# A change to a kernel

A Trainium2 kernel in raw Bass. Each change is traced through the code before it is run; then its result is given, and at the end why.

## The inputs

From the reference program:

~~~python
kernel_name = 'mk_recurrent_d2_jaxref_r8_d9c046'
~~~

The reference program's inputs, by name, type and shape:

~~~text
L0_attn_x: float32 [4, 1024, 128]
L0_attn_Wq: float32 [128, 128]
L0_attn_bq: float32 [128]
L0_attn_Wk: float32 [128, 128]
L0_attn_bk: float32 [128]
L0_attn_Wv: float32 [128, 128]
L0_attn_bv: float32 [128]
L0_attn_Wo: float32 [128, 128]
L0_attn_bo: float32 [128]
L0_attn_rel_table: float32 [255, 8]
L0_ffn_gate_w: float32 [128, 8]
L0_ffn_gate_b: float32 [8]
L0_ffn_expert_w: float32 [8, 128, 128]
L0_ffn_expert_b: float32 [8, 128]
L1_attn_Wq: float32 [128, 128]
L1_attn_Wk: float32 [128, 128]
L1_attn_Wv: float32 [128, 128]
L1_attn_Wo: float32 [128, 128]
L1_attn_lq1: float32 [8]
L1_attn_lk1: float32 [8]
L1_attn_lq2: float32 [8]
L1_attn_lk2: float32 [8]
L1_ffn_router_w: float32 [8, 128]
L1_ffn_w1: float32 [8, 256, 128]
L1_ffn_b1: float32 [8, 256]
L1_ffn_w2: float32 [8, 128, 256]
L1_ffn_b2: float32 [8, 128]
~~~

## The kernel

This version passes the check below. Parts that the changes do not touch are left out, as marked.

~~~python
import concourse.bass as bass
from concourse import mybir
from collections import namedtuple
from contextlib import ExitStack
import numpy as np
F32 = mybir.dt.float32
BF16 = mybir.dt.bfloat16
ALU = mybir.AluOpType
ACT = mybir.ActivationFunctionType
AX = mybir.AxisListType
P = 128
B, S, D = 4, 1024, 128
T = B * S
# ... lines 14 to 16 left out
H = 16
DH = 8
PAIRS = H // 2
NB = S // P
SLOTS = 6
# ... lines 22 to 25 left out
ROWS = SLOTS * DH
HALF = P // 2
KD = HALF + ROWS
KM = ROWS + 3
MAXLEN = 128
# ... lines 31 to 45 left out
QR = 4
NR = 2
def position_table_rows(rel):
# ... lines 49 to 51 left out
    for a in range(2):
        rows = rel[np.clip(HALF * a + MAXLEN - 1 - v - late, 0, 2 * MAXLEN - 2)].T
        out[HALF * a:HALF * a + ROWS] = np.tile(rows, (SLOTS, 1))
# ... lines 55 to 60 left out
Step = namedtuple("Step", "kind u jb part n k need first last before room", defaults=(None,) * 10)
def block_order(layer, u):
    k = u % NB
    return k if layer == 0 else (NB - 1 - k // 2 if k % 2 == 0 else k // 2)
def is_near(layer, ib, jb):
    return layer == 0 and abs(ib - jb) <= 1
# ... lines 67 to 77 stand in the diff
     "nsub": (4.61, -1.79), "nexp": (3.27, -0.96), "exp": (1.05, 0.77), "av": (3.46, 2.63),
     "out": (3.47, -1.8)},
    {"max": (-0.8, 0.88), "mrow": (-1.23, -3.79), "msplit": (-0.49, -0.06), "exp": (1.26, 0.87),
     "av": (1.88, 0.48), "out": (-1.53, -0)}]
NEAR_BY, STAY = (274, 309), (0.03, 0.4)
class Task:
    def __init__(self, engine, step, cost, after, aim, slot_of=None):
        self.engine, self.step, self.cost, self.after, self.aim, self.slot_of = engine, step, cost, after, aim, slot_of
        self.end, self.open, self.then = None, 0, []
def attention_tasks(layer):
    tasks, aim, far_list = {}, AIM[layer], []
    seen, told = COST["seen"], COST["told"]
    def add(engine, step, cost, after, share=0., aimed=None, slot_of=None):
        at, width = aim[aimed or step.kind]
        key = (engine, step.kind, step.u, step.jb, step.part)
        tasks[key] = Task(engine, step, cost, [(k, t) for k, t in after if k is not None], step.u + at + width * share, slot_of)
        return key
# ... lines 95 to 101 stand in the diff
        ib = block_order(layer, u)
        keys = NB if layer == 0 else ib + 1
        fars = [jb for jb in range(keys) if not is_near(layer, ib, jb)]
        nears = [jb for jb in range(keys) if is_near(layer, ib, jb)]
        loaded = [(last("ocopy", u - QR), COST["q_in"])]
        copies, maxima, taken = {}, [], []
        if layer == 0:
# ... lines 109 to 115 left out
            chain = last("maxt", u - 1)
            for c in range(CH):
                for k, jb in enumerate(nears[1:]):
                    final = jb == nears[-1]
                    chain = add("dve", Step("nmax", u, jb, c, first=k == 0, last=final), COST["nlast" if final else "nmax"],
                                [(copies[jb, c], told), (copies[nears[0], c], told), (chain, 0)], c / 2 + k / 4)
            for i, (jb, c) in enumerate((jb, c) for jb in fars for c in range(2)):
# ... lines 123 to 129 stand in the diff
            for seg, (j0, j1) in enumerate(far_keys(ib)):
                if j1 > j0:
                    g = min(4, 512 // (j1 - j0))
# ... lines 133 to 156 stand in the diff
        for k, jb in enumerate(nears):
            order.insert(min(len(order), 2 + 2 * k), jb)
        values = []
        for k, jb in enumerate(order):
            after = [(last("ocopy", u - 1), told)]
            if jb in fars:
# ... lines 163 to 169 stand in the diff
                    done.setdefault(("first", u), made)
                after.append((far_list[-1] if far_list else None, 0))
            value = add("pe", Step("av", u, jb), COST["av"], after + [(exps[jb, c], told) for c in range(2)], k / len(order))
# ... lines 173 to 175 left out
            done["av", u, jb - ib] = value
# ... lines 177 to 189 left out
def attention_plan(layer):
    tasks = attention_tasks(layer)
    for t in tasks.values():
        for k, _ in t.after:
            tasks[k].then.append(t)
            t.open += 1
    plan = {e: [] for e in ("pe", "act", "dve", "pool", "sp")}
    free, ready = dict.fromkeys(plan, 0), {e: [t for t in tasks.values() if t.engine == e and t.open == 0] for e in plan}
    shape, slots, holder, queue = "rows", [0] * SLOTS2, {}, {"act": [], "dve": []}
# ... lines 199 to 201 left out
    while any(ready.values()):
        choice = None
        for e in plan:
# ... lines 205 to 211 stand in the diff
                    at = max(at, min(idle))
                if t.slot_of and queue[e][0] != t.slot_of:
                    continue
                if e == "pe" and t.step.kind in ("mrow", "oback", "oturn"):
                    if misc_held:
                        continue
                    at = max(at, misc_free)
# ... lines 219 to 225 stand in the diff
                    choice = at, t
        at, t = choice
# ... lines 228 to 239 stand in the diff
                queue["dve" if it.kind in ("max", "maxt") else "act"].append(key)
                it = it._replace(n=n)
            misc_held |= it.kind in ("mrow", "oback", "oturn")
        t.end = free[e] = at + cost
        if t.slot_of:
# ... lines 245 to 251 stand in the diff
        for v in t.then:
            v.open -= 1
            if v.open == 0:
                ready[v.engine].append(v)
    return numbered(layer, plan)
def numbered(layer, plan):
    made, users, count = {}, [None] * SLOTS2, {"dve": 0, "act": 0, "far": 0, "misc": 0, "av": 0}
    firsts, lasts = {}, {}
    for e in ("pe", "dve"):
        for it in plan[e]:
            firsts.setdefault((e, it.kind, it.u), it)
            lasts[e, it.kind, it.u] = it
    for n, it in enumerate(x for x in plan["pool"] if x.kind == "nsub"):
        made["nsub", it.u, it.jb, it.part] = n
    for n, it in enumerate(x for x in plan["act"] if x.kind == "nexp"):
        made["nexp", it.u, it.jb, it.part] = n
    def total(kind, u, jb=None):
        return max(v for k, v in made.items() if k[:2] == (kind, u) and jb in (None, k[2]))
# ... lines 270 to 276 stand in the diff
            made[it.kind, it.u, it.jb, it.part] = count[side]
            count[side] += 1
            if it.kind == "exp":
                if it.part == 0:
                    made["far", it.u, it.jb, None] = count["far"]
                    count["far"] += 1
                it = it._replace(need=made["far", it.u, it.jb, None])
        elif it.kind == "av":
            near = is_near(layer, block_order(layer, it.u), it.jb)
            it = it._replace(need=total("nexp" if near else "exp", it.u, it.jb), k=count["av"],
                             n=None if near else made["far", it.u, it.jb, None], **edge)
            made["av", it.u, it.jb, None] = count["av"]
            if not near:
                made["left", it.n] = count["av"]
            count["av"] += 1
        elif it.kind in ("mrow", "oback", "oturn"):
            it = it._replace(k=count["misc"])
            count["misc"] += 1
# ... lines 295 to 308 stand in the diff
            it = it._replace(need=total("av", it.u))
        act.append(it)
    dve = []
    for it in plan["dve"]:
        if it.kind in ("max", "maxt"):
            it = it._replace(k=made[it.kind, it.u, it.jb, it.part], first=firsts["dve", it.kind, it.u] == it,
                             last=lasts["dve", it.kind, it.u] == it)
        elif it.kind == "nmax":
            start = max(0, block_order(0, it.u) - 1)
            it = it._replace(need=max(made["near", it.u, jb, it.part] for jb in ((start, it.jb) if it.first else (it.jb,))))
# ... lines 319 to 330 stand in the diff
        def sb(name, shape, dt=F32):
            return ctx.enter_context(nc.sbuf_tensor(name, shape, dt))
        def sem(name):
            return ctx.enter_context(nc.semaphore(name))
        def dram(name, shape, dt=F32):
            return nc.dram_tensor(name, shape, dt, kind="Internal").ap()
        bank = ctx.enter_context(nc.psum_tensor("bank", [P, 8, 512], F32))
        eye = sb("eye", [P, P])
        eye_b = sb("eye_b", [P, P], BF16)
        mask_b = sb("mask_b", [P, 2, P], BF16)
        rank = sb("rank", [P, GT, E])
        levels = sb("levels", [KD, 2])
        rel_t = sb("rel_t", [KD, YW], BF16)
        col = sb("col", [P, 5])
        bk2 = sb("bk2", [P, 2])
# ... lines 346 to 352 stand in the diff
        lam_s = sb("lam_s", [P, 4])
        w = {}
        for layer in range(2):
            w["o", layer] = sb(f"wo{layer}", [P, P])
        gate_w = [sb("gate_w0", [P, E]), sb("gate_w1", [P, E])]
        out_b = [sb("out_b0", [E, P]), sb("out_b1", [E, P])]
        KS = sb("KS", [P, 2, 2, PAIRS, S], BF16)
        QS = sb("QS", [P, QR, PAIRS, 2, P], BF16)
        QN = sb("QN", [KD, NR, PAIRS, HALF, 2, 2], BF16)
        QP = sb("QP", [KD, NR, HALF, H, 2], BF16)
        VV = sb("VV", [P, 2, NB, 168])
        newton = sb("newton", [P, 8])
# ... lines 365 to 370 stand in the diff
        setup_done = sem("setup_done")
        lam_exp = sem("lam_exp")
        lam_sum = sem("lam_sum")
        setup = ctx.enter_context(ExitStack())
        def setup_sb(name, shape, dt=F32):
            return setup.enter_context(nc.sbuf_tensor(name, shape, dt))
# ... lines 377 to 389 left out
        with nc.Block() as block:
            @block.sync
            def _(sp):
                for dst, src in loads:
                    sp.dma_start(dst, src).then_inc(weights_in, 16)
            @block.gpsimd
            def _(pool):
                pool.memset(QN[:, :, :, :, :, :].bitcast(F32), 0.0)
# ... lines 398 to 409 stand in the diff
            def _(dve):
                dve.memset(KS[:, 0, :, :, :].bitcast(F32), TWO_ONES)
# ... lines 412 to 433 left out
            def _(act):
# ... lines 435 to 458 left out
        def token_stage(layer, x_src, stage):
# ... lines 460 to 462 left out
            v_ones = sem(n + "v_ones")
            def local(name, shape, dt=F32):
                return stage.enter_context(nc.sbuf_tensor(f"{n}{name}", shape, dt))
# ... lines 466 to 489 left out
            x_in, x_free = sem(n + "x_in"), sem(n + "x_free")
            xn_ready, xt_psum, xt_ready = sem(n + "xn_ready"), sem(n + "xt_psum"), sem(n + "xt_ready")
            proj_psum, proj_used = sem(n + "proj_psum"), sem(n + "proj_used")
            f_ready, p1_ready, r_ready, p2_ready = (sem(n + s) for s in ("f_ready", "p1_ready", "r_ready", "p2_ready"))
            parts_ready, v_ready, qk_stored, v_stored = (sem(n + s) for s in ("parts_ready", "v_ready", "qk_stored", "v_stored"))
            logits_psum, c_ready, ct_psum, ct_ready, bias_psum, bias_used = (
                sem(n + s) for s in ("logits_psum", "c_ready", "ct_psum", "ct_ready", "bias_psum", "bias_used"))
            diff_ready, lean_ready = sem(n + "diff_ready"), sem(n + "lean_ready")
            hid_psum, hid_ready = sem(n + "hid_psum"), sem(n + "hid_ready")
            y_psum, y_used = sem(n + "y_psum"), sem(n + "y_used")
            acc_ready, ge_ready, g_ready, g_stored = (sem(n + s) for s in ("acc_ready", "ge_ready", "g_ready", "g_stored"))
            expert_in, proj_in = sem(n + "expert_in"), sem(n + "proj_in")
# ... lines 502 to 531 left out
            with nc.Block() as block:
                @block.gpsimd
                def _(pool):
                    pool.dma_start(X[:, :, :], x_v[0]).then_inc(x_in, 16)
                    pool.memset(VA[:, :, :, VD:VD + 1], 1.0).then_inc(v_ones, 1)
                    def parts(f):
                        pool.wait_ge(p1_ready, f + 1)
                        pool.tensor_tensor(FR[:, 0:streams, :], FQ[:, 0:streams, :], PARTS[:, 0, 0:streams, :],
                                           ALU.subtract).then_inc(r_ready, 1)
                        pool.wait_ge(p2_ready, f + 1)
                        pool.tensor_tensor(PARTS[:, 2, 0:streams, :], FR[:, 0:streams, :], PARTS[:, 1, 0:streams, :],
                                           ALU.subtract).then_inc(parts_ready, 1)
# ... lines 544 to 550 left out
                def _(sp):
                    def store_v(f):
                        sp.wait_ge(v_ready, f + 1)
                        sp.dma_start(v_v[f], VA[:, :, :, :].rearrange("p t h d -> p t (h d)")).then_inc(v_stored, 16)
                    def store_qk(b, c):
                        f, span = 2 * b + c, slice(c * GROUP, (c + 1) * GROUP)
                        sp.wait_ge(parts_ready, f + 1)
                        for s in range(streams):
                            for part, s0, ns, step in (QRUNS if s == 0 else KRUNS):
                                for hh in range(2):
                                    half = PARTS[hh * HALF:(hh + 1) * HALF, part, s, :]
                                    sp.dma_start(qk_dram[s][b][hh, s0:s0 + step * (ns - 1) + 1:step, :, :, span].rearrange("s d p t -> (d p) s t"),
                                                 half[:, None, :].broadcast_to([HALF, ns, GROUP])).then_inc(qk_stored, 16)
                    def store_gate(f):
                        sp.wait_ge(g_ready, f + 1)
                        sp.dma_start(g_v[f], G[:, :, :]).then_inc(g_stored, 16)
                    for name in "qkv":
                        sp.dma_start(w[name, layer][:, :], ins[f"W{name}{layer}"]).then_inc(proj_in, 16)
                    for to, src in expert_loads:
                        sp.dma_start(to, src).then_inc(expert_in, 16)
                    sp.wait_ge(v_ones, 1)
# ... lines 572 to 581 left out
                    sp.wait_ge(v_stored, 16 * GROUPS + 1)
                    sp.wait_ge(qk_stored, 96 * streams * GROUPS + 1)
                    sp.wait_ge(g_stored, 16 * GROUPS + 1)
                @block.scalar
                def _(act):
                    if layer == 0:
                        act.wait_ge(setup_done, 2)
                    def body(kind, f, p, k):
# ... lines 590 to 596 left out
                        if kind == "gate":
# ... lines 598 to 601 left out
                            else:
                                act.activation(GE[:, :, :], ACC[:, p, :, :], ACT.Tanh, scale=0.5)
                                act.activation(HA[:, :, :], ACC[:, p, :, :], ACT.Copy, scale=0.5).then_inc(ge_ready, 1)
                        if kind == "front" and k == 1:
                            act.wait_ge(xt_psum, f + 1)
                            act.activation(XT[:, p, :], bank[:, SMALL, :], ACT.Copy).then_inc(xt_ready, 1)
# ... lines 608 to 617 left out
                        if kind == "front" and k == 3:
                            act.wait_ge(qk_stored, f * 96 * streams + 1)
                            act.wait_ge(f_ready, f + 1)
                            act.activation(PARTS[:, 0, 0:streams, :], FQ[:, 0:streams, :], ACT.Copy).then_inc(p1_ready, 1)
                        if kind == "front" and k == 4 and layer == 1:
                            act.wait_ge(diff_ready, f + 1)
                            act.activation(lean[:, :], MX[:, 2, :], ACT.Tanh, scale=0.5).then_inc(lean_ready, 1)
                        if kind == "front" and k == 6:
                            act.wait_ge(ct_psum, f + 1)
                            act.activation(CT[:, :], bank[0:E, SMALL, :], ACT.Copy).then_inc(ct_ready, 1)
                        if kind == "front" and k == 7:
                            act.wait_ge(r_ready, f + 1)
                            act.activation(PARTS[:, 1, 0:streams, :], FR[:, 0:streams, :], ACT.Copy).then_inc(p2_ready, 1)
# ... lines 631 to 635 left out
                def _(pe):
# ... lines 637 to 703 left out
                def _(dve):
# ... lines 705 to 761 left out
                    def route(f, p):
# ... lines 763 to 773 left out
                        else:
# ... lines 775 to 777 left out
                            dve.tensor_tensor(MX[:, 2, :], MX[:, 1, :], MX[:, 0, :], ALU.subtract).then_inc(diff_ready, 1)
# ... lines 779 to 814 left out
        def attention_stage(layer, x_src, dst, stage):
            plan = attention_plan(layer)
            n = f"a{layer}_"
            def local(name, shape, dt=F32):
                return stage.enter_context(nc.sbuf_tensor(f"{n}{name}", shape, dt))
            EX = local("EX", [P, ER[layer], H, P])
            if layer == 0:
                SN = local("SN", [P, 2, 3, CH, CQ * H * 2])
                MB = local("MB", [P, H, P])
                PN = local("PN", [P, CQ * H * 2])
                PM = local("PM", [P, H, P])
            else:
                M3 = local("M3", [P, H, 3])
                ON = local("ON", [P, H, 2 * DH])
                OD = local("OD", [P, PAIRS, 2 * DH])
                OQ = local("OQ", [P, PAIRS, 2 * DH])
                SS = local("SS", [P, PAIRS])
                RS = local("RS", [P, PAIRS])
# ... lines 833 to 839 stand in the diff
            OT = local("OT", [P, P])
            XG = local("XG", [P, 2, 2, P])
            XO = local("XO", [P, 2, P])
            kv_in = [sem(n + f"kv_in{i}") for i in range(2)]
            q_in = [sem(n + f"q_in{i}") for i in range(QR)]
            m_in = [sem(n + f"m_in{i}") for i in range(QR)]
            max_psum, max_used = sem(n + "max_psum"), sem(n + "max_used")
            perm_done, pm_ready = sem(n + "perm_done"), sem(n + "pm_ready")
            m_ready, m_psum, m_split = sem(n + "m_ready"), sem(n + "m_psum"), sem(n + "m_split")
            act_psum, act_done, av_done = sem(n + "act_psum"), sem(n + "act_done"), sem(n + "av_done")
            nsub_done, nexp_done, m_copied = sem(n + "nsub_done"), sem(n + "nexp_done"), sem(n + "m_copied")
            o_copied, ob_psum, o_normed, ot_psum, ot_ready, s_psum = (
# ... lines 852 to 857 stand in the diff
            VD = DH * (1 + layer)
            VH = H if layer == 0 else PAIRS
# ... lines 860 to 864 left out
            AV, MISC = 2 * SLOTS2, 2 * SLOTS2 + 1
# ... lines 866 to 869 left out
            def near(u, jb):
# ... lines 871 to 877 left out
            def as_banks(a, half):
                return a[:, 8 * half:8 * half + 8, :].rearrange("p (k hh) i -> p hh k i", hh=2)
# ... lines 880 to 898 left out
            def far_scores(pe, it, rows):
# ... lines 900 to 906 left out
                if masked:
                    for hh in range(2):
                        last = pe.matmul(bank[:, 2 * it.n + hh, :].rearrange("p (h i) -> p h i", h=4), eye_b[:, :],
                                         mask_b[:, 1:2, :].broadcast_to([P, 4, P]), start=False, stop=True,
                                         skip_group_check=True)
                return last
            def row_scores(pe, it):
                seg, p0, g, j0, width = it.part
                for k in range(g):
                    for hh in range(2):
                        rows = slice(hh * HALF, hh * HALF + ROWS)
# ... lines 918 to 920 left out
                if seg == 0:
                    for hh in range(2):
                        last = pe.matmul(bank[:, 2 * it.n + hh, :].rearrange("p (h j) -> p h j", h=4), eye_b[:, :],
                                         mask_b[:, 0:1, :].broadcast_to([P, 4, P]), start=False, stop=True,
                                         skip_group_check=True)
                return last
            with nc.Block() as block:
                @block.sync
                def _(sp):
                    def load_q(u):
                        r, i0 = u % QR, block_of(u) * P
                        for half in range(2):
                            for hh in range(2):
                                if layer == 0 or hh == half:
                                    src = qk_dram[0][u // NB][hh].rearrange("s d p t -> (s d) p t")
                                    sp.dma_start(QS[half * HALF:half * HALF + ROWS, r, :, hh, :], src[:, :, i0:i0 + P]).then_inc(q_in[r], 16)
                    def load_kv(b):
# ... lines 938 to 942 left out
                        sp.dma_start(VV[:, b % 2, :, 0:VH * (VD + 1)], v_v[b]).then_inc(kv_in[b % 2], 16)
# ... lines 944 to 948 left out
                    for it in plan["sp"]:
                        u = it.u
                        if it.kind == "msplit":
                            sp.wait_ge(m_split, u + 1)
                            for hh in range(2):
                                for k in range(3):
# ... lines 955 to 960 stand in the diff
                                load_q(u + QR)
                            if u % NB == NB - 1 and u // NB + 2 < B:
                                load_kv(u // NB + 2)
                        if it.kind == "final":
                            sp.wait_ge(final_done, u + 1)
                            if layer == 0:
                                sp.dma_start(dst.rearrange("(u p) d -> u p d", p=P)[row_of(u)], XO[:, u % 2, :])\
                                  .then_inc(stored[u % 2], 16)
                            else:
                                natural = dst.rearrange("(u a i) d -> u i a d", a=2, i=HALF)[row_of(u)]
                                sp.dma_start(natural, XO[:, u % 2, :]).then_inc(stored[u % 2], 16)
                    for r in range(2):
                        sp.wait_ge(stored[r], 16 * UNITS // 2)
                @block.gpsimd
                def _(pool):
# ... lines 976 to 983 left out
                    for it in plan["pool"]:
                        u = it.u
                        if it.kind == "perm":
                            r, q = u % NR, u % QR
                            pool.wait_ge(q_in[q], QD * (u // QR + 1))
                            if u >= NR:
                                pool.wait_ge(act_psum, it.need + 1)
                            for a in range(2):
                                rows = slice(a * HALF, a * HALF + ROWS)
                                pool.tensor_copy(QN[rows, r, :, :, a, :], QS[rows, q, :, a, :].rearrange("k p (q b) -> k p q b", b=2))
                                last = pool.tensor_copy(QP[rows, r, :, :, a],
                                                        QS[rows, q, :, :, :].rearrange("k p h (q b) -> k q (p h) b", b=2)[:, :, :, a])
                                if a == 0:
                                    pool.drain()
# ... lines 998 to 1017 stand in the diff
                            pool.tensor_tensor(OD[:, :, :], both[:, :, 0, :], both[:, :, 1, :], ALU.add)
                            pool.drain()
                            pool.tensor_tensor(OQ[:, :, :], OD[:, :, :], OD[:, :, :], ALU.mult)
# ... lines 1021 to 1031 left out
                            pool.tensor_tensor(OF[:, :].rearrange("p (h d) -> p h d", d=VD), OD[:, :, :],
                                              RS[:, :, None].broadcast_to([P, PAIRS, VD]), ALU.mult)\
                               .then_inc(o_normed, 1)
                        elif it.kind == "final" and u + 2 < UNITS:
                            load_xg(u + 2)
                @block.scalar
# ... lines 1038 to 1053 stand in the diff
                            act.activation(as_banks(EX[:, it.need % ER[layer]], part), by_head, ACT.Exp, scale=SCALE).then_inc(act_done, 1)
                        elif kind == "nexp":
                            act.wait_ge(nsub_done, it.need + 1)
                            sn = near_buffer(u, jb)[:, part, :]
                            act.activation(sn, sn, ACT.Exp, scale=SCALE).then_inc(nexp_done, 1)
                        elif kind == "ocopy":
                            act.wait_ge(av_done, it.need + 1)
                            if u:
                                act.wait_ge(ob_psum, u)
# ... lines 1063 to 1071 stand in the diff
                            act.wait_ge(ot_psum, u + 1)
                            act.activation(OT[:, :], bank[:, MISC, 0:P], ACT.Copy).then_inc(ot_ready, 1)
                @block.tensor
                def _(pe):
                    def slot_free(it):
                        if it.before is not None:
                            side, k = it.before
                            pe.wait_ge(max_used if side == "dve" else act_done, k + 1)
                    units, batches = set(), set()
# ... lines 1081 to 1087 stand in the diff
                                batches.add(u // NB)
                                pe.wait_ge(kv_in[u // NB % 2], KVD * (u // NB // 2 + 1))
                            if u not in units:
                                units.add(u)
                                pe.wait_ge(q_in[r], QD * (u // QR + 1))
                        if kind == "max" and layer == 0:
                            far_scores(pe, it, ROWS).then_inc(max_psum, 1)
                        elif kind == "near":
                            pe.wait_ge(perm_done, u + 1)
                            near_scores(pe, it).then_inc(act_psum, 1)
                        elif kind == "max":
                            row_scores(pe, it).then_inc(max_psum, 1)
                        elif kind == "maxt":
                            pe.wait_ge(pm_ready, u + 1)
                            for k in range(8):
                                last = pe.transpose(bank[:, 2 * it.n + k // 4, k % 4 * P:(k % 4 + 1) * P], PM[:, 8 * part + k, :], eye[:, :])
                            last.then_inc(max_psum, 1)
                        elif kind == "mrow":
                            if it.k:
# ... lines 1107 to 1123 stand in the diff
                                pe.wait_ge(nexp_done, it.need + 1)
                            else:
                                pe.wait_ge(act_done, it.need + 1)
                            if it.first and u:
                                pe.wait_ge(o_copied, u)
                            for h in range(H):
# ... lines 1130 to 1138 left out
                        elif kind == "oback":
                            if it.k:
                                pe.wait_ge(misc_used, it.k)
# ... lines 1142 to 1145 left out
                        elif kind == "oturn":
                            if it.k:
                                pe.wait_ge(misc_used, it.k)
                            pe.wait_ge(o_normed, u + 1)
                            pe.transpose(bank[:, MISC, 0:P], OF[:, :], eye[:, :]).then_inc(ot_psum, 1)
# ... lines 1151 to 1158 left out
                def _(dve):
                    fresh = set()
                    for it in plan["dve"]:
                        kind, u, jb, part = it.kind, it.u, it.jb, it.part
                        if kind in ("max", "maxt"):
                            dve.wait_ge(max_psum, it.k + 1)
                            mb = slot_banks(it)
                        if kind == "max" and layer == 0:
# ... lines 1167 to 1171 left out
                            dve.tensor_tensor(pm, mb.rearrange("p hh (k i) -> p hh k i", k=4), pm, ALU.max).then_inc(max_used, 1)
# ... lines 1173 to 1175 left out
                        elif kind == "nmax":
                            dve.wait_ge(act_done, it.need + 1)
                            before = near_buffer(u, jb - 1)[:, part, :] if it.first else PN[:, :]
                            if it.last:
                                dve.tensor_tensor(as_near(PM, part), near_view(near_buffer(u, jb)[:, part, :]), near_view(before), ALU.max)
                            else:
# ... lines 1182 to 1187 stand in the diff
                                dve.drain()
                                dve.sem_inc(m_ready, 1)
                        elif kind == "max":
                            seg, p0, g, j0, width = part
                            if it.first and u >= 2:
                                dve.wait_ge(m_psum, u - 1)
                            segs = 1 + sum(j > i for i, j in far_keys(block_of(u)))
                            target = M[:, u % 2, :] if segs == 1 else M3[:, :, seg]
                            dve.tensor_reduce(target.rearrange("p (hh k) -> p hh k", hh=2)[:, :, p0:p0 + g],
                                              mb[:, :, 0:g * width].rearrange("p hh (k j) -> p hh k j", k=g),
                                              AX.X, ALU.max).then_inc(max_used, 1)
                            if it.last:
                                dve.drain()
                                if segs > 1:
# ... lines 1202 to 1219 stand in the diff
                            dve.reciprocal(RC[:, :], o[:, :, VD])
                            dve.drain()
                            if layer == 0:
                                dve.tensor_tensor(OF[:, :].rearrange("p (h d) -> p h d", d=VD), o[:, :, 0:VD],
                                                  RC[:, :, None].broadcast_to([P, H, VD]), ALU.mult)\
                                   .then_inc(misc_used, 1)
                                dve.drain()
                                dve.sem_inc(o_normed, 1)
                            else:
# ... lines 1229 to 1231 left out
                                dve.tensor_tensor(ON[:, :, :], o[:, :, 0:VD], RC[:, :, None].broadcast_to([P, H, VD]),
                                                  ALU.mult).then_inc(misc_used, 1)
                                dve.drain()
                                dve.sem_inc(on_ready, 1)
                        elif kind == "final":
# ... lines 1237 to 1241 left out
                            dve.tensor_tensor(XO[:, r, :], bank[:, MISC, P:2 * P], XG[:, r, 1, :], ALU.mult)\
                               .then_inc(misc_used, 1)
# ... lines 1244 to 1246 left out
        for layer, (src, dst) in enumerate(((xf, x_mid), (x_mid, out))):
# ... lines 1248 to 1251 left out
def kernel(L0_attn_x, L0_attn_Wq, L0_attn_bq, L0_attn_Wk, L0_attn_bk, L0_attn_Wv, L0_attn_bv, L0_attn_Wo, L0_attn_bo,
# ... lines 1253 to 1257 left out
    def rows(a):
# ... lines 1259 to 1294 left out
~~~

## The check

Each version is built for the chip and then run in the instruction-level simulator with its race detector on. The run must end, and the outputs must be finite and agree with the reference within bounds. A version can fail by a data race, a semaphore race, a deadlock, NaN or inf, wrong values, a read of memory that it has not written, or a refusal by the build. The simulator fills memory that was never written with NaN and refuses most reads of bytes that still belong to an earlier tile.

## Change 1, to the kernel above

~~~diff
--- before.py
+++ after.py
@@ -67,11 +67,12 @@
 def far_keys(ib):
     width = ib * P
     return [(0, width)] if width <= 512 else [(0, 512), (512, width)]
-COST = {"far": 264, "near": 1270, "maxt": 880, "mb": 230, "av": 870, "mrow": 110, "oback": 440, "oturn": 110, "oproj": 430,
-        "mask": 450, "switch": 150, "evict": 1028, "nexp": 1068, "ocopy": 600, "oturned": 277, "mcopy": 277,
+COST = {"far": 264, "near": 1270, "maxt": 880, "mstore": 400, "mb": 700, "av": 870, "mrow": 110, "oback": 440, "oturn": 110, "oproj": 430,
+        "mask": 450, "evict": 1028, "nexp": 1068, "ocopy": 600, "oturned": 277, "mcopy": 277,
         "take": 1221, "nmax": 1225, "nlast": 2100, "split": 1300, "onorm": (613, 1056), "final": 750,
-        "nsub": 2645, "perm": 6480, "orms": 8540, "rows": 4000, "seen": 310, "told": 80, "rows_in": 2100, "q_in": 5700}
-SHAPE = {"max": "rows", "exp": "rows", "mb": "rows", "near": "all", "av": "columns"}
+        "nsub": 2645, "perm": 6480, "orms": 8540, "rows": 4000, "seen": 310, "told": 80, "rows_in": 2100, "mb_in": 4000, "q_in": 5700}
+SHAPE = {"max": "rows", "exp": "rows", "av": "columns"}
+SWITCH = {"rows": {"columns": 115, "all": 120}, "columns": {"rows": 175, "all": 180}, "all": {"rows": 90, "columns": 90}}
 AIM = [
     {"perm": (1.63, -2.74), "near": (-0.45, 0.3), "nmax": (0.36, -1.17), "max": (-0.04, 0.61),
      "maxt": (0.44, 0.13), "mrow": (-1.4, 5.87), "msplit": (-1.46, 1.23), "mb": (-2.61, -1.71),
@@ -95,7 +96,7 @@
     def ring(step, cost, taker, taken, after, share, taker_after=()):
         made = add("pe", step, cost, list(after) + [(k, 0) for k, _ in taker_after if step.kind != "exp"], share)
         return made, add(taker, step, taken, [(made, seen)] + list(taker_after), share, slot_of=made)
-    done, split_by = {}, "dve" if layer == 0 else "pool"
+    done = {}
     def last(name, u):
         return done.get((name, u))
     for u in range(UNITS):
@@ -123,7 +124,7 @@
                 maxima.append(ring(Step("max", u, jb, c), COST["far"], "dve", COST["take"], loaded, i / 12, [(chain, 0)]))
             for c in range(2):
                 taken.append(ring(Step("maxt", u, None, c), COST["maxt"], "dve", COST["take"],
-                                  [(k, told + 60) for _, k in maxima], c / 2, [(last("msplit", u - 2), 0)])[1])
+                                  [(k, told + 60) for _, k in maxima], c / 2, [(last("mrow", u - 2), seen)])[1])
             done["maxt", u] = taken[-1]
         else:
             m = [Step("max", u, ib, (0, p0, 4, ib * P, P)) for p0 in (0, 4)]
@@ -133,24 +134,22 @@
                     m += [Step("max", u, None, (1 + seg, p0, g, j0, j1 - j0)) for p0 in range(0, PAIRS, g)]
             for i, step in enumerate(m):
                 columns = 2 * step.part[2] * step.part[4]
-                cost = columns * 0.258 + (COST["mask"] + COST["switch"] if step.jb == ib else 0)
+                cost = columns * 0.258 + (COST["mask"] + SWITCH["rows"]["all"] if step.jb == ib else 0)
                 taken.append(ring(step, cost, "dve", columns * 1.035 + 160, loaded, i / len(m), [(last("mrow", u - 2), seen)])[1])
         ready = told + 60 + (300 if layer else 0)
         done["mrow", u] = add("pe", Step("mrow", u), COST["mrow"], [(k, ready) for k in taken] + [(last("first", u - 2), 0)])
-        if layer == 0:
-            split = add("dve", Step("msplit", u), COST["split"], [(done["mrow", u], seen)])
-        else:
-            split = add("act", Step("mcopy", u), COST["mcopy"], [(done["mrow", u], seen), (last("msplit", u - 1), told)], aimed="msplit")
-            split = add("pool", Step("msplit", u), COST["split"], [(split, told)])
-        done["msplit", u] = split
-        rows = [(add("sp", Step("msplit", u), COST["rows"], [(split, told)]), COST["rows_in"])]
+        copied = add("act", Step("mcopy", u), COST["mcopy"], [(done["mrow", u], seen), (last("msplit", u - 2), told),
+                                                              (last("mstore", u - 2), COST["rows_in"])], aimed="msplit")
+        done["msplit", u] = add("pool", Step("msplit", u), COST["split"], [(copied, told)])
+        rows = [(add("sp", Step("msplit", u), COST["rows"], [(done["msplit", u], told)]), COST["rows_in"])]
         exps = {}
         if layer == 0:
-            mb = [ring(Step("mb", u, None, c), COST["mb"], "act", COST["evict"], rows, c / 2,
-                       [(k, told) for k in done.get(("nsub", u - 1), [])]) for c in range(2)]
-            done["first", u] = mb[0][0]
+            done["mstore", u] = add("sp", Step("mstore", u), COST["mstore"], [(copied, told), (last("mb", u - 2), COST["mb_in"])],
+                                    aimed="msplit")
+            done["mb", u] = add("sp", Step("mb", u), COST["mb"], [(done["mstore", u], COST["rows_in"])]
+                                + [(k, told) for k in done.get(("nsub", u - 1), [])])
             for i, (jb, c) in enumerate((jb, c) for jb in nears for c in range(CH)):
-                sub = add("pool", Step("nsub", u, jb, c), COST["nsub"], [(k, told) for _, k in mb], i / 6)
+                sub = add("pool", Step("nsub", u, jb, c), COST["nsub"], [(done["mb", u], COST["mb_in"])], i / 6)
                 done.setdefault(("nsub", u), []).append(sub)
                 exps[jb, c] = add("act", Step("nexp", u, jb, c), COST["nexp"], [(sub, told)], i / 6)
         order = list(fars)
@@ -163,7 +162,7 @@
                 g = len(far_list)
                 room = [(far_list[g - ER[layer]], seen)] if g >= ER[layer] else []
                 for c in range(2):
-                    cost = COST["far"] + (COST["mask"] + COST["switch"] if layer == 1 and jb == ib else 0)
+                    cost = COST["far"] + (COST["mask"] + SWITCH["rows"]["all"] if layer == 1 and jb == ib else 0)
                     made, exps[jb, c] = ring(Step("exp", u, jb, c), cost, "act", COST["evict"], rows + [(last("exp", 0), 0)],
                                              k / len(order), room)
                     done["exp", 0] = made
@@ -205,7 +204,7 @@
             open_steps = []
             for t in ready[e]:
                 at = start(t)
-                if e == "pe" and t.step.kind in ("max", "maxt", "near", "mb", "exp"):
+                if e == "pe" and t.step.kind in ("max", "maxt", "near", "exp"):
                     idle = [x for n, x in enumerate(slots) if n not in holder.values()]
                     if not idle:
                         continue
@@ -219,7 +218,7 @@
                 open_steps.append((at, t))
             if open_steps:
                 first = min(at for at, _ in open_steps)
-                stay = [STAY[layer] * (e == "pe" and SHAPE.get(t.step.kind, "turn") == shape) for _, t in open_steps]
+                stay = [STAY[layer] * (e == "pe" and SHAPE.get(t.step.kind, "all") == shape) for _, t in open_steps]
                 aim, at, _, t = min((t.aim - s, at, n, t) for n, ((at, t), s) in enumerate(zip(open_steps, stay))
                                     if at <= first + NEAR_BY[layer])
                 if choice is None or at < choice[0]:
@@ -228,12 +227,12 @@
         e, it = t.engine, t.step
         cost = t.cost
         if e == "pe":
-            wanted = SHAPE.get(it.kind, "turn")
-            cost += COST["switch"] * (wanted != shape)
+            wanted = SHAPE.get(it.kind, "all")
+            cost += SWITCH[shape].get(wanted, 0)
             shape = wanted
             if layer == 1 and it.jb == block_order(1, it.u) and it.kind in ("max", "exp"):
                 shape = "all"
-            if it.kind in ("max", "maxt", "near", "mb", "exp"):
+            if it.kind in ("max", "maxt", "near", "exp"):
                 n = min((x, n) for n, x in enumerate(slots) if n not in holder.values())[1]
                 key = ("pe", it.kind, it.u, it.jb, it.part)
                 holder[key] = n
@@ -245,7 +244,7 @@
             it = it._replace(n=holder.pop(t.slot_of))
             slots[it.n] = t.end + COST["told"]
             queue[e].pop(0)
-        if it.kind in ("mcopy", "onorm") or (e == "dve" and it.kind in ("msplit", "final")):
+        if it.kind in ("mcopy", "onorm") or (e == "dve" and it.kind == "final"):
             misc_held, misc_free = False, t.end + COST["told"]
         plan[e].append(it)
         ready[e].remove(t)
@@ -270,7 +269,7 @@
     pe = []
     for it in plan["pe"]:
         edge = {"first": firsts["pe", it.kind, it.u] == it, "last": lasts["pe", it.kind, it.u] == it}
-        if it.kind in ("max", "maxt", "near", "mb", "exp"):
+        if it.kind in ("max", "maxt", "near", "exp"):
             side = "dve" if it.kind in ("max", "maxt") else "act"
             it = it._replace(k=count[side], before=users[it.n])
             users[it.n] = side, count[side]
@@ -295,14 +294,12 @@
         pe.append(it)
     act = []
     for it in plan["act"]:
-        if it.kind in ("near", "mb", "exp"):
+        if it.kind in ("near", "exp"):
             it = it._replace(k=made[it.kind, it.u, it.jb, it.part])
         if it.kind == "exp":
             it = it._replace(need=made["far", it.u, it.jb, None])
             if it.need >= ER[layer]:
                 it = it._replace(room=made["left", it.need - ER[layer]] + 1)
-        elif it.kind == "mb" and it.u:
-            it = it._replace(room=total("nsub", it.u - 1) + 1)
         elif it.kind == "nexp":
             it = it._replace(need=made["nsub", it.u, it.jb, it.part])
         elif it.kind == "ocopy":
@@ -319,12 +316,11 @@
         dve.append(it)
     pool = []
     for it in plan["pool"]:
-        if it.kind == "nsub":
-            it = it._replace(need=total("mb", it.u))
-        elif it.kind == "perm" and it.u >= NR:
+        if it.kind == "perm" and it.u >= NR:
             it = it._replace(need=total("near", it.u - NR))
         pool.append(it)
-    return {"pe": pe, "act": act, "dve": dve, "pool": pool, "sp": plan["sp"]}
+    sp = [it._replace(room=total("nsub", it.u - 1) + 1) if it.kind == "mb" and it.u else it for it in plan["sp"]]
+    return {"pe": pe, "act": act, "dve": dve, "pool": pool, "sp": sp}
 def build(nc, ins, out):
     ctx = ExitStack()
     with ctx:
@@ -346,7 +342,6 @@
         bv = sb("bv", [P, D])
         bo = sb("bo", [1, D])
         ones_row = sb("ones_row", [1, P])
-        add3 = sb("add3", [P, P], BF16)
         gate_b = sb("gate_b", [P, E])
         lam_in = sb("lam_in", [P, 4, DH])
         lam_w = sb("lam_w", [P, 2, DH])
@@ -365,6 +360,7 @@
         x_mid = dram("x_mid", (T, D))
         g_dram = dram("g_dram", (T, D))
         qk_dram = dram("qk_dram", (3, B, 2, SLOTS, DH, PAIRS, S), BF16)
+        m_dram = dram("m_dram", (2, H * P))
         v_dram = [dram("v_dram0", (T, H * (DH + 1))), dram("v_dram1", (T, PAIRS * (2 * DH + 1)))]
         weights_in = sem("weights_in")
         waited = sem("waited")
@@ -398,12 +394,6 @@
                 pool.memset(QP[:, :, :, :, :].bitcast(F32), 0.0)
                 pool.memset(KS[:, 1, :, :, :].bitcast(F32), TWO_ONES)
                 pool.memset(ones_row[:, :], 1.0)
-                pool.memset(add3[:, :], 1.0)
-                pool.drain()
-                for hh in range(2):
-                    pool.memset(add3[hh * HALF:hh * HALF + 32, :], 0.0)
-                    pool.memset(add3[hh * HALF + 32:hh * HALF + ROWS, :], 0.0)
-                pool.drain()
                 pool.memset(VV[:, :, :, :], 0.0).then_inc(setup_done, 1)
                 pool.drain()
             @block.vector
@@ -833,7 +823,8 @@
                 rms_tmp = local("rms_tmp", [P, PAIRS])
             M = local("M", [P, 2, H])
             MP = local("MP", [H, 2, 3, P], BF16)
-            MR = local("MR", [H, P])
+            MR = local("MR", [H, 2, P])
+            MS = local("MS", [H, P])
             OS = local("OS", [P, 512])
             RC = local("RC", [P, H])
             OF = local("OF", [P, P])
@@ -852,6 +843,7 @@
                 sem(n + s) for s in ("o_copied", "ob_psum", "o_normed", "ot_psum", "ot_ready", "s_psum"))
             misc_used = sem(n + "misc_used")
             on_ready = sem(n + "on_ready")
+            m_stored, mb_in = sem(n + "m_stored"), sem(n + "mb_in")
             xg_in = [sem(n + f"xg_in{i}") for i in range(2)]
             final_done = sem(n + "final_done")
             stored = [sem(n + f"stored{i}") for i in range(2)]
@@ -955,6 +947,17 @@
                                     row = hh * HALF + ROWS + k
                                     sp.dma_start(QS[row:row + 1, u % QR, :, hh, :], MP[hh * PAIRS:(hh + 1) * PAIRS, u % 2, k, :])\
                                       .then_inc(m_in[u % QR], 16)
+                        if it.kind == "mstore":
+                            sp.wait_ge(m_copied, u + 1)
+                            if u >= 2:
+                                sp.wait_ge(mb_in, 16 * (u - 1))
+                            sp.dma_start(m_dram[u % 2].rearrange("(h i) -> h i", h=H), MR[:, u % 2, :]).then_inc(m_stored, 16)
+                        if it.kind == "mb":
+                            sp.wait_ge(m_stored, 16 * (u + 1))
+                            if u:
+                                sp.wait_ge(nsub_done, it.room)
+                            sp.dma_start(MB[:, :, :].rearrange("p h i -> p (h i)"), m_dram[u % 2:u % 2 + 1, :].broadcast_to([P, H * P]))\
+                              .then_inc(mb_in, 16)
                         if it.kind == "ocopy":
                             sp.wait_ge(o_copied, u + 1)
                             if u + QR < UNITS:
@@ -998,20 +1001,20 @@
                             last.then_inc(perm_done, 1)
                             pool.drain()
                         elif it.kind == "nsub":
-                            pool.wait_ge(act_done, it.need + 1)
+                            pool.wait_ge(mb_in, 16 * (u + 1))
                             sn = near_buffer(u, it.jb)[:, it.part, :]
                             pool.tensor_tensor(near_view(sn), near_view(sn), as_near(MB[:, :, :], it.part), ALU.add)\
                                 .then_inc(nsub_done, 1)
                         elif it.kind == "msplit":
                             mp = MP[:, u % 2, :, :]
                             pool.wait_ge(m_copied, u + 1)
-                            pool.tensor_copy(mp[:, 0], MR[:, :])
+                            pool.tensor_copy(mp[:, 0], MR[:, u % 2, :])
                             pool.drain()
-                            pool.tensor_tensor(MR[:, :], MR[:, :], mp[:, 0], ALU.subtract)
+                            pool.tensor_tensor(MS[:, :], MR[:, u % 2, :], mp[:, 0], ALU.subtract)
                             pool.drain()
-                            pool.tensor_copy(mp[:, 1], MR[:, :])
+                            pool.tensor_copy(mp[:, 1], MS[:, :])
                             pool.drain()
-                            pool.tensor_tensor(mp[:, 2], MR[:, :], mp[:, 1], ALU.subtract).then_inc(m_split, 1)
+                            pool.tensor_tensor(mp[:, 2], MS[:, :], mp[:, 1], ALU.subtract).then_inc(m_split, 1)
                         elif it.kind == "orms":
                             pool.wait_ge(on_ready, u + 1)
                             both = ON[:, :, :].rearrange("p (a two) d -> p a two d", two=2)
@@ -1038,16 +1041,12 @@
                 def _(act):
                     for it in plan["act"]:
                         kind, u, jb, part = it.kind, it.u, it.jb, it.part
-                        if kind in ("near", "mb", "exp"):
+                        if kind in ("near", "exp"):
                             act.wait_ge(act_psum, it.k + 1)
                             src = slot_banks(it)
                             by_head = src.rearrange("p hh (k i) -> p hh k i", k=4)
                         if kind == "near":
                             act.activation(near_buffer(u, jb)[:, part, :], src.rearrange("p b c -> p (b c)"), ACT.Copy).then_inc(act_done, 1)
-                        elif kind == "mb":
-                            if it.room:
-                                act.wait_ge(nsub_done, it.room)
-                            act.activation(as_banks(MB, part), by_head, ACT.Copy).then_inc(act_done, 1)
                         elif kind == "exp":
                             if it.room:
                                 act.wait_ge(av_done, it.room)
@@ -1063,9 +1062,11 @@
                             act.activation(OS[:, :], bank[:, AV, :], ACT.Copy).then_inc(o_copied, 1)
                         elif kind == "mcopy":
                             act.wait_ge(m_psum, u + 1)
-                            if u:
-                                act.wait_ge(m_split, u)
-                            act.activation(MR[:, :], bank[0:H, MISC, 0:P], ACT.Copy, scale=-1.0).then_inc(misc_used, 1)
+                            if u >= 2:
+                                act.wait_ge(m_split, u - 1)
+                                if layer == 0:
+                                    act.wait_ge(m_stored, 16 * (u - 1))
+                            act.activation(MR[:, u % 2, :], bank[0:H, MISC, 0:P], ACT.Copy, scale=-1.0).then_inc(misc_used, 1)
                             act.drain()
                             act.sem_inc(m_copied, 1)
                         elif kind == "oturned":
@@ -1081,7 +1082,7 @@
                     for it in plan["pe"]:
                         kind, u, jb, part = it.kind, it.u, it.jb, it.part
                         r = u % QR
-                        if kind in ("max", "maxt", "near", "mb", "exp"):
+                        if kind in ("max", "maxt", "near", "exp"):
                             slot_free(it)
                         if kind in ("max", "near"):
                             if u // NB not in batches:
@@ -1107,17 +1108,8 @@
                                 pe.wait_ge(misc_used, it.k)
                             pe.wait_ge(m_ready, u + 1)
                             pe.transpose(bank[0:H, MISC, 0:P], M[:, u % 2, :], eye[:, :]).then_inc(m_psum, 1)
-                        elif kind == "mb":
+                        elif kind == "exp":
                             pe.wait_ge(m_in[r], 96 * (u // QR + 1))
-                            for k in range(4):
-                                for hh in range(2):
-                                    rows = slice(hh * HALF, hh * HALF + KM)
-                                    last = pe.matmul(bank[:, 2 * it.n + hh, k * P:(k + 1) * P], add3[rows, :],
-                                                     QS[rows, r, 4 * part + k, hh, :], start=k == 0, stop=True, skip_group_check=True)
-                            last.then_inc(act_psum, 1)
-                        elif kind == "exp":
-                            if layer == 1:
-                                pe.wait_ge(m_in[r], 96 * (u // QR + 1))
                             far_scores(pe, it, KM).then_inc(act_psum, 1)
                         elif kind == "av":
                             if near(u, jb):
@@ -1182,6 +1174,8 @@
                                 dve.tensor_tensor(PN[:, :], near_buffer(u, jb)[:, part, :], before, ALU.max)
                             dve.drain()
                         elif kind == "maxt":
+                            if it.first and u >= 2:
+                                dve.wait_ge(m_psum, u - 1)
                             dve.tensor_reduce(M[:, u % 2, :].rearrange("p (hh k) -> p k hh", hh=2)[:, 4 * part:4 * part + 4, :],
                                               mb.rearrange("p b (k hh j) -> p (b k) hh j", k=2, hh=2), AX.X, ALU.max).then_inc(max_used, 1)
                             if it.last:
@@ -1202,18 +1196,6 @@
                                     dve.tensor_reduce(M[:, u % 2, :], M3[:, :, 0:segs], AX.X, ALU.max)
                                     dve.drain()
                                 dve.sem_inc(m_ready, 1)
-                        elif kind == "msplit":
-                            mp = MP[:, u % 2, :, :]
-                            mt = bank[0:H, MISC, 0:P]
-                            dve.wait_ge(m_psum, u + 1)
-                            dve.tensor_scalar(mp[:, 0], mt, -1.0, None, ALU.mult)
-                            dve.drain()
-                            dve.scalar_tensor_tensor(MR[:, :], mt, -1.0, mp[:, 0], ALU.mult, ALU.subtract)\
-                               .then_inc(misc_used, 1)
-                            dve.drain()
-                            dve.tensor_copy(mp[:, 1], MR[:, :])
-                            dve.drain()
-                            dve.tensor_tensor(mp[:, 2], MR[:, :], mp[:, 1], ALU.subtract).then_inc(m_split, 1)
                         elif kind == "onorm":
                             o = bank[:, MISC, :].rearrange("p (h d) -> p h d", d=32)
                             dve.wait_ge(ob_psum, u + 1)
~~~

### Trace

1. Hunks in diff order:
 - COST, SHAPE and SWITCH: scheduling costs; `mstore` and `mb_in` added.
 - `ring`/`done`: `split_by` dropped. `maxt` u now follows `mrow` u-2.
 - Attention tasks: both layers use act `mcopy`, then pool `msplit`. Layer 0 gains sp `mstore` and sp `mb`; `nsub` follows `mb`.
 - Far `exp` cost, slot kinds, shape choice and MISC release: `mb` leaves the PSUM ring; the release set loses dve `msplit`.
 - `numbered`: `mb` gets `room` on sp; `nsub` loses `need`.
 - `build`: `add3` and its memsets go; DRAM `m_dram` (2, 2048) is added.
 - Stage: MR becomes [H, 2, P], MS [H, P] is added, plus semaphores `m_stored` and `mb_in`.
 - sp gets the `mstore` and `mb` DMAs. Pool `nsub` waits `mb_in`; `msplit` uses MS.
 - act loses `mb` and its `mcopy` waits change. PE loses `mb`, and `exp` waits `m_in` in both layers.
 - dve `maxt` gains an `m_psum` wait and dve `msplit` goes.

2. MISC ownership. `mrow` k waits `misc_used >= it.k`. The old layer 0 increment was in dve `msplit`; now act `mcopy` has `.then_inc(misc_used, 1)` after its only PSUM read. One increment per `mrow` remains. `mcopy` waits `m_psum >= u + 1`, which the transpose itself increments. The bank handoff closes.

3. M double buffer. Is M[:, u % 2] overwritten before its transpose reads it? At u=0 and u=1 there is no earlier reader. At u=2 the first `maxt` waits `m_psum >= 1`, so transpose 0 has finished; at u=31 it waits 30, transpose 29. Formerly dve waited on `m_psum` in its `msplit`; the added wait replaces that.

4. MR and MS. `mcopy` 2 writes MR[:, 0] after `m_split >= 1` and, in layer 0, `m_stored >= 16`. Split 0 and store 0 read that half. MS is touched only by pool `msplit`. Its first read follows a write and `pool.drain()`; between the previous unit's last `tensor_tensor` read and the next unit's write to MS stands the `pool.drain()` behind the next unit's first `tensor_copy`. No stale source appears. MP[:, u % 2] against earlier row DMAs: split 2 needs `mcopy` 2, hence `mrow` 2, which the plan places after the first exp of unit 0. That exp waits `m_in[0] >= 96`, so the six row DMAs have landed. The removed `mb` matmul used to carry that wait; the now unconditional wait in `exp` carries it.

5. m_dram and MB lifetimes. `mb` u waits `m_stored >= 16 * (u + 1)`, then reads row u % 2. `mstore` 2 rewrites row 0 after `mb_in >= 16`, so `mb` 0 has read it. MB is rewritten by `mb` u after `nsub_done >= it.room`, all adds of u-1. Pool waits `mb_in >= 16 * (u + 1)` before reading. The DMA has DRAM source and SBUF destination, float32 on both sides, with [128, 2048] elements on each side. Repeating a source is allowed.

6. Does `m_stored` mix two transfers? `mstore` u waits only for `m_copied >= u + 1` and `mb` u-2. Nothing printed forces `mb` u-1 before it on sp. If the plan gives store 1, store 2, `mb` 1, then `m_stored >= 32` can meet increments of both stores. The Trainium skill's DMA page says one semaphore shared by two in-flight DMAs can be satisfied early, and completion is not FIFO. Using the costs near the start: `mb` 1 needs about four `nsub` of 2645 and a `perm` of 6480 after `mb` 0, roughly 24 µs after `mcopy` 0, while `mcopy` 2 needs about two DVE units near 20 µs each. There `mb` 1 comes first. Later units are closely balanced, so this remains schedule-dependent and open.

7. Which head does each row of MR hold? `maxt` writes `M[:, u % 2, :].rearrange("p (hh k) -> p k hh", hh=2)`: column = 8*hh + pair. `mrow` transposes M, so PSUM row and MR row r = 8*hh + pair. The row DMAs agree: `MP[hh * PAIRS:(hh + 1) * PAIRS, ...]` takes rows 0..7 for hh=0 and 8..15 for hh=1. Row 0 is pair 0 hh 0; row 1 is pair 1 hh 0; row 8 is pair 0 hh 1; row 15 is pair 7 hh 1.

8. Which order must MB have? The removed writer was `act.activation(as_banks(MB, part), by_head, ACT.Copy)`. `as_banks` is `a[:, 8 * half:8 * half + 8, :].rearrange("p (k hh) i -> p hh k i", hh=2)`, so MB index = 8*part + 2*k + hh = 2*pair + hh. The matmul source was `QS[rows, r, 4 * part + k, hh, :]`, confirming pair = 4*part + k. EX is laid out through the same function.

9. Could `as_near` want the other order? Its body is left out and the diff does not alter it. It is also applied to PM. PE transposes `PM[:, 8 * part + k, :]` into bank k // 4, column block k % 4. dve then reads `"p b (k hh j) -> p (b k) hh j"` with k=2, hh=2: index 8*part + 4*b + 2*k + hh has pair 4*part + 2*b + k. PM is thus also 2*pair + hh, and the reader of MB stays on that order.

10. What do the new DMAs write? `m_dram[u % 2].rearrange("(h i) -> h i", h=H)` from `MR[:, u % 2, :]` puts MR row r at floats 128*r to 128*r+127. `MB[:, :, :].rearrange("p h i -> p (h i)")` loads those floats unchanged, so MB[:, r] = MR row r. By index:
 - MB[0]: pair 0 hh 0 wanted, row 0, right.
 - MB[1]: pair 0 hh 1 wanted (row 8), row 1 = pair 1 hh 0 received.
 - MB[8]: pair 4 hh 0 wanted (row 4), row 8 = pair 0 hh 1 received.
 - MB[15]: row 15, right.
 Only indices 0 and 15 map to themselves; fourteen of sixteen heads get another head's negative maximum.

11. Does the error cancel? `nsub` adds MB to near scores and `nexp` exponentiates them. Far scores take the maximum through QS rows in `far_scores(pe, it, KM)`, still in the right head order. AV accumulates both kinds into one numerator and denominator, so near terms carry the factor exp(SCALE * (own max - other max)) and far terms do not. The normalisation by RC cannot remove it. Differences of row maxima are ordinary finite numbers, so values stay finite but wrong, in every layer 0 unit.

12. Weighing: the head permutation in `mstore`/`mb` is certain on every schedule and hits fourteen heads. The shared `m_stored` count is possible only if the plan issues `mstore` u+1 before `mb` u. Buffer handoffs otherwise close. The forecast is finite output disagreeing with the reference, with a semaphore race as the lesser alternative.

Verdict before the run: it gives wrong values (chance of passing: 4 in 100).

### Result

The version produced NaN or inf.

~~~text
NonfiniteError: dt.float32@a0_SN_set+5120:[[12288, 128], [1, 1024]]_acted has 292 nonfinite elements, 0.2227783203125%
~~~

## Trying a fix

Steps 7, 8 and 10 found this fault. The message names `a0_SN_set+5120`, `_acted`: 292 of 128 x 1024 elements, or 0.2227783203125%, are nonfinite after `nexp`, whose sums carry another head's maximum and overflow. Step 6's shared `m_stored` is mended too. The store must write index 2*pair + hh.

~~~diff
--- before.py
+++ after.py
@@ -844,5 +844,5 @@
             misc_used = sem(n + "misc_used")
             on_ready = sem(n + "on_ready")
-            m_stored, mb_in = sem(n + "m_stored"), sem(n + "mb_in")
+            m_stored, mb_in = [sem(n + f"m_stored{i}") for i in range(2)], sem(n + "mb_in")
             xg_in = [sem(n + f"xg_in{i}") for i in range(2)]
             final_done = sem(n + "final_done")
@@ -952,7 +952,9 @@
                             if u >= 2:
                                 sp.wait_ge(mb_in, 16 * (u - 1))
-                            sp.dma_start(m_dram[u % 2].rearrange("(h i) -> h i", h=H), MR[:, u % 2, :]).then_inc(m_stored, 16)
+                            for hh in range(2):
+                                sp.dma_start(m_dram[u % 2].rearrange("(k hh i) -> hh k i", hh=2, i=P)[hh],
+                                             MR[hh * PAIRS:(hh + 1) * PAIRS, u % 2, :]).then_inc(m_stored[u % 2], 16)
                         if it.kind == "mb":
-                            sp.wait_ge(m_stored, 16 * (u + 1))
+                            sp.wait_ge(m_stored[u % 2], 32 * (u // 2 + 1))
                             if u:
                                 sp.wait_ge(nsub_done, it.room)
@@ -1066,5 +1068,5 @@
                                 act.wait_ge(m_split, u - 1)
                                 if layer == 0:
-                                    act.wait_ge(m_stored, 16 * (u - 1))
+                                    act.wait_ge(m_stored[u % 2], 32 * (u // 2))
                             act.activation(MR[:, u % 2, :], bank[0:H, MISC, 0:P], ACT.Copy, scale=-1.0).then_inc(misc_used, 1)
                             act.drain()
~~~

MR row 8*hh + pair now lands at MB index 2*pair + hh, so each near score subtracts its own maximum. Two stores per unit add 32. A store of unit u+2 follows `mb` u, which waited on the same semaphore; `mcopy` u waits for store u-2 through 32 * (u // 2). One more semaphore per layer is a small risk. The early stop may hide a later fault, such as a race or a deadlock in the new schedule, but none is evident. Chance of passing: 85 in 100.

The patched version passed the check.

The run confirms that storing row 8*hh + pair at block 2*pair + hh cures the fault, though the patched version was not run on a chip. It does not show that the parity pair of `m_stored` semaphores was needed. The round trip through `m_dram` stays, now with two stores per unit in place of one.

## Why change 1 failed

A buffer that goes through DRAM keeps its writer's block order unless the store or the load reorders it, and the order that arrives has to be the one its readers index. The rule comes from the code's own layouts. Before the change the matmul source `QS[rows, r, 4 * part + k, hh, :]` and `as_banks(MB, part)` named pair and hh explicitly. A chip would be harmed too: the addresses are the same there, and the near terms would be wrong or infinite.

The trace in hindsight. Steps 7 to 10 have the right indices. Step 11 chose the wrong symptom: "Differences of row maxima are ordinary finite numbers, so values stay finite but wrong". The differences are finite, but `nexp` takes an exponential of them with `scale=SCALE`, and with another head's maximum nothing printed bounds its argument. The input values are not printed, so the gap could not be computed, but inf should have been weighed against merely wrong values, since the check fails a version for either. Step 12 repeated "finite output" from step 11.

Step 6 rightly left the shared `m_stored` open. The increments of store u+1 are safe for the wait of `mb` u only when they are ordered after that wait or after the increments of store u, and nothing printed forces either. The patched version gives each parity its own semaphore, where store u+2 follows `mb` u. Whether the plan ever issued store u+1 before `mb` u is not shown.

To carry over. When a softmax maximum is rerouted through a flat DRAM buffer, compare, index by index, the head order that the store and the load deliver with the order that the reader indexes; if they differ, treat the following Exp as unbounded and consider inf before merely wrong values.
